# A change to a kernel

A Trainium2 kernel in raw Bass. Each change is traced through the code before it is run; then its result is given, and at the end why.

## The inputs

The reference program's inputs, by name, type and shape:

~~~text
x: float32 [1, 1024, 128]
ctx_1024: float32 [1, 6404, 128]
g_xattn: float32 [1]
g_ffn: float32 [1]
L0_xattn_Wq: float32 [128, 128]
L0_xattn_Wkv: float32 [16, 128]
L0_xattn_Wc: float32 [128, 128]
L0_ffn_rW1: float32 [128, 512]
L0_ffn_rb1: float32 [512]
L0_ffn_rW2: float32 [512, 512]
L0_ffn_rb2: float32 [512]
L0_ffn_rW3: float32 [512, 8]
L0_ffn_rb3: float32 [8]
L0_ffn_eW1: float32 [8, 128, 512]
L0_ffn_eb1: float32 [8, 512]
L0_ffn_eW2: float32 [8, 512, 128]
L0_ffn_eb2: float32 [8, 128]
~~~

## The kernel

This version passes the check below. Parts that the changes do not touch are left out, as marked.

~~~python
from contextlib import ExitStack
import concourse.bass as bass
from concourse import mybir
F32 = mybir.dt.float32
F32R = mybir.dt.float32r
BF16 = mybir.dt.bfloat16
U32 = mybir.dt.uint32
ALU = mybir.AluOpType
ACT = mybir.ActivationFunctionType
AX = mybir.AxisListType
P = 128
D = 128
TOK = 1024
NT = TOK // P
M = 6404
PAIRS = M // 2
NKV = -(-PAIRS // P)
TAIL = PAIRS - (NKV - 1) * P
H, DH = 16, 8
HALF = 512
NL = TOK // HALF
SCALE = 1.0 / (DH ** 0.5)
EPS = 1e-5
HID = 4 * D
KH = HID // P
E, TOPK = 8, 2
CAP = int(TOK / E * 1.25)
SLOTS = E * CAP
NS = SLOTS // P
NG, GH = 4, 4
RS = 32
W = 256
NQ = TOK // W
TQ = W // P
HB = HALF // W
NCH = 8
CH_ENDS = [2 * -(-PAIRS * (c + 1) // (2 * NCH)) for c in range(NCH)]
CHUNKS = [(0 if c == 0 else CH_ENDS[c - 1], CH_ENDS[c]) for c in range(NCH)]
CHUNK = max(e - b for b, e in CHUNKS)
MID = CHUNKS[NCH // 2][0]
NKG = -(-PAIRS // HALF)
LOWEST = -3.0e38
SEARCHED = NT - 2
STEP = CHUNKS[1][1] - CHUNKS[1][0]
LEAD = 5
FAR = 16384.0
def program(nc, x, ctx_mem, g_xattn, g_ffn, Wq, Wkv, Wc, rW1, rb1, rW2, rb2, rW3, rb3, eW1, eb1, eW2, eb2, out):
    kv = ctx_mem.rearrange("a m d -> (a m) d")
    kv_pairs = ctx_mem.rearrange("a (r two) d -> (a r) (two d)", two=2)
    xf = x.rearrange("a l d -> (a l) d")
    outf = out.rearrange("a l d -> (a l) d")
    with ExitStack() as stack:
        def sb(name, shape, dt=F32):
            return stack.enter_context(nc.sbuf_tensor(name, shape, dt))
        def sem(name):
            return stack.enter_context(nc.semaphore(name))
        ps = stack.enter_context(nc.psum_tensor("ps", [P, 8 * HALF], F32))
        def bank(b, n=1):
            return ps[:, b * HALF:(b + n) * HALF]
        ident = sb("ident", [P, P])
# ... lines 61 to 64 left out
        C_WQ, C_WC, C_WKV, C_B, C_ROW = 0, 128, 256, 272, 320
# ... lines 66 to 76 left out
        rw1_sb = sb("rw1_sb", [P, HID])
        rw2_sb = sb("rw2_sb", [P, KH, HID])
        rw3_sb = sb("rw3_sb", [P, KH, E])
# ... lines 80 to 85 left out
        def sba(name, shape, dt=F32):
            return attention.enter_context(nc.sbuf_tensor(name, shape, dt))
        kv_nat = sba("kv_nat", [P, NKV, 2, D])
        shared = sba("shared", [P, 4 * PAIRS], F32R)
# ... lines 90 to 98 left out
        q_rows = sba("q_rows", [P, NG, TOK], F32R)
        with ExitStack() as early:
            gain = early.enter_context(nc.sbuf_tensor("gain", [P, 3, CHUNK], F32))
            q_nat = early.enter_context(nc.sbuf_tensor("q_nat", [P, NT, D], F32))
            sel_hi = early.enter_context(nc.sbuf_tensor("sel_hi", [P, H, RS], F32R))
            sel_lo = early.enter_context(nc.sbuf_tensor("sel_lo", [P, H, RS], F32R))
            pick_p = early.enter_context(nc.sbuf_tensor("pick_p", [P, NT, P], BF16))
# ... lines 106 to 150 left out
        ge = sba("ge", [P, 8])
        k_low = sba("k_low", [P, 1])
        k_sgn = sba("k_sgn", [P, 1])
        k_one = sba("k_one", [P, 1])
        v_ext = sba("v_ext", [P, NT, RS])
        mx = sba("mx", [P, NT, H])
        nm_hi = shared[0:H, 0:TOK]
        nm_lo = shared[0:H, TOK:2 * TOK]
        kd_a = shared[:, 2 * TOK:2 * TOK + HALF]
        chosen = kd_blk[:].bitcast(F32)[:, 0:2, 0:CHUNK]
        m_rows = [nc.dram_tensor(f"m_rows{i}", [P * NCH, CHUNK], F32) for i in range(SEARCHED)]
        kv_flat = kv_nat[:].rearrange("p t two d -> p (t two d)")
        m_all = (kv_flat[:, 0:PAIRS], kv_flat[:, PAIRS:2 * PAIRS])
        probs = kv_flat[:, 0:8 * W].rearrange("p (a j l) -> p a j l", a=2, j=GH)
        av = kv_flat[:, 8 * W:16 * W].rearrange("p (a g l) -> p a g l", a=2, g=NG)
        mem = kv_flat[:, 16 * W:16 * W + TOK].rearrange("p (t d) -> p t d", t=NT)
        memT = kv_flat[:, 16 * W + TOK:16 * W + 2 * TOK]
        memT_d = kv_flat[:, 16 * W + 2 * TOK:16 * W + 2 * TOK + HALF]
        rise = kv_flat[:, 16 * W:16 * W + 4 * HALF].rearrange("p (b k) -> p b k", b=4)
# ... lines 170 to 177 left out
        with ExitStack() as hidden:
            h1 = hidden.enter_context(nc.sbuf_tensor("h1", [P, KH, TOK], F32))
            h2 = hidden.enter_context(nc.sbuf_tensor("h2", [P, KH, TOK], F32))
# ... lines 181 to 218 left out
        xn_rows = nc.dram_tensor("xn_rows", [TOK, D], F32)
# ... lines 220 to 230 left out
        s_sc = sem("scores_ready"); s_scd = sem("score_gains_product"); s_rl = sem("gains_ready"); s_qn = sem("q_nat_ready"); s_pair = [sem("pair0_gathered"), sem("pair1_gathered")]; s_kd = sem("pairs_differenced"); s_qnp = sem("q_nat_product"); s_dots = sem("pair_products_ready"); s_kz = sem("key_blocks_zeroed"); s_scu = sem("scores_used"); s_idx = sem("idx_ready")
        s_diag = sem("diag_ready"); s_row = sem("id_row_product"); s_rowc = sem("id_row_copied")
        s_q4 = sem("q_rows_product"); s_qa = sem("q_rows_ready"); s_cr = sem("best_chunk_ready"); s_mst = [sem(f"m_rows_stored{i}") for i in range(SEARCHED)]; s_ch = [sem("chunk0_gathered"), sem("chunk1_gathered")]; s_own = sem("own_row_ready"); s_at = sem("winning_pair_ready"); s_dot = sem("dot_ready"); s_hits = sem("hits_ready")
        s_first = sem("first_ready"); s_slot = sem("slots_product"); s_pk = sem("picks_ready")
        s_rows = sem("rows_product"); s_count = sem("row_count_ready"); s_idxc = sem("row_list_ready")
        s_mem = [sem(f"mem_gathered{j}") for j in range(4)]
        s_mT = sem("mem_transposed"); s_mTs = sem("memT_copied"); s_mkv = sem("mkv_product")
        s_ka = sem("keys_rounded"); s_kb = sem("mkv_ready"); s_md = sem("memT_differences"); s_kdp = sem("key_differences_product"); s_kda = sem("key_differences_rounded"); s_kdb = sem("key_difference_blocks"); s_p1d = sem("rises_product"); s_p1r = sem("rises_ready")
        s_p1 = sem("logits_for_max_ready"); s_p1u = sem("logits_for_max_used")
        s_nmrow = [sem(f"minus_max_row{L}") for L in range(NQ)]
        s_lg = sem("logits_ready"); s_ex = sem("probs_ready"); s_avd = sem("av_done"); s_avc = sem("av_copied")
        s_avT = sem("av_transposed"); s_att = sem("att_ready"); s_attT = sem("att_transposed"); s_attTs = sem("attT_copied")
        s_wc = sem("projected"); s_x1 = sem("x1_ready")
        s_dve = sem("dve_step"); s_dveb = sem("dve_attention_step"); s_pool = sem("pool_step")
        s_h1 = sem("h1_products"); s_h1s = sem("h1_ready"); s_h2 = sem("h2_products"); s_h2s = sem("h2_ready")
        s_r = sem("router_logits"); s_m8 = sem("router_sorted"); s_e8 = sem("router_exp")
        s_mask = sem("mask_ready"); s_pos = sem("positions_ready"); s_tok = sem("token_numbers_ready")
        s_xst = sem("xn_rows_stored"); s_pb = sem("place_picks_ready"); s_iw = sem("info_weights_ready"); s_pw = sem("weight_picks_ready"); s_inw = sem("info_weights_product"); s_in = sem("info_product")
        s_tokr = sem("slot_rows_ready"); s_rt = [sem(f"routed_gathered{t}") for t in range(NS)]
        s_dT = sem("routed_transposed"); s_dTs = sem("dT_copied")
# ... lines 251 to 255 left out
        KV_PIECE = 5
# ... lines 257 to 260 left out
        def item_of(e, k):
            return KH * e + k + turned_for[e].stop
        def item_of_turn(t):
            e = next(e for e in range(E) if t in turned_for[e])
            return KH * e + t
        combine_at = lambda i: ((0, 1, 2, 7)[i // 2] * HALF + (i % 2) * 2 * D)
        def turned_by(c):
            return 2 * -(-CHUNKS[c][1] // HALF)
        def turns_at(c):
            upto = [4, 6, 8, 10, 11, 13, 2 * NKG, 2 * NKG]
            return range(upto[c - 1], upto[c])
        def max_jobs(T):
            units = H // (2 if T <= 4 else 1)
            jobs = []
            for i in range(NT):
                jobs += [(i, u) for u in range(units)]
                if i:
                    jobs.insert(len(jobs) - units + 1, (i - 1, None))
            return jobs + [(NT - 1, None)]
        def by_rise(T, m):
            return max_jobs(T)[m][1] is not None and m in jobs_at(T, -1)
        def place_of(T, m):
            return m % (4 if m in jobs_at(T, -1) else 2)
        def rises_before(T, m):
            return sum(by_rise(T, k) for k in range(m))
        def heads_of(T, unit):
            hu = 2 if T <= 4 else 1
            g, j = divmod(unit * hu, GH)
            return g, j, j + hu
        def max_turns(T):
            jobs = max_jobs(T)
            return [jobs.index((TQ * (q + 1) - 1, None)) + 1 for q in range(NQ)]
        def jobs_at(T, step):
            n, steps = len(max_jobs(T)), NQ * NG * T
            def upto(x):
                return min(n, max_turns(T)[0] + LEAD + -(-(x + 1) * n // steps))
            return range(0 if step < 0 else upto(step - 1), upto(step))
        HIDDEN_AT = {0: [(1, 0)], 1: [(1, 1), (1, 2)], 2: [(1, 3)], 4: [(2, 0)], 6: [(2, 1)], 8: [(2, 2)]}
        def by_count(eng, emit):
            with eng.register("rows_" + str(eng.engine).split(".")[-1]) as reg:
                eng.wait_ge(s_count, 1)
                eng.reg_load(reg, n_rows[0:1, 0:1])
                n = eng.snap(reg, min_val=1, max_val=TOK)
                with eng.If(n <= 3 * P):
                    emit(3)
                with eng.Else():
                    with eng.If(n <= 4 * P):
                        emit(4)
                    with eng.Else():
                        emit(NT)
        @block.sync
        def _(sp):
# ... lines 313 to 318 left out
                             rows.rearrange("(t p) d -> p t d", p=P)).then_inc(s_kv[j], 16)
            sp.dma_start(kv_nat[0:TAIL, NKV - 1].rearrange("p two d -> p (two d)"),
                         kv_pairs[(NKV - 1) * P:PAIRS, :]).then_inc(s_kv[5], 16)
            for i in range(SEARCHED):
                for c in range(NCH):
                    sp.wait_ge(s_scu, i * NCH + c + 1)
                    sp.dma_start(m_rows[i].rearrange("(p c) k -> p c k", c=NCH)[:, c, :],
                                 m_all[i % 2][:, c * STEP:c * STEP + CHUNK]).then_inc(s_mst[i], 16)
            def minus_max_rows(T):
                for q, done in enumerate(max_turns(T)):
                    sp.wait_ge(s_p1u, done)
                    cols = slice(q * W, (q + 1) * W)
                    for r, src in ((3 * DH, nm_hi), (3 * DH + 1, nm_lo)):
                        sp.dma_start(q_rows[r:P:RS, :, cols].bitcast(F32), src[:, cols].bitcast(F32)
                                     ).then_inc(s_nmrow[q], 16)
                    if q == 0:
                        sp.dma_start(rw1_sb[:], rW1).then_inc(s_w, 16)
                        sp.dma_start(rw2_sb[:], rW2.rearrange("(k p) n -> p k n", p=P)).then_inc(s_w, 16)
                        sp.dma_start(rw3_sb[:], rW3.rearrange("(k p) n -> p k n", p=P)).then_inc(s_w, 16)
                        sp.dma_start(ew1_sb[:], eW1.rearrange("e c h -> c e h")).then_inc(s_w, 16)
                    if q == 1:
                        sp.dma_start(ew2_sb[:], eW2.rearrange("e (k p) c -> p e k c", p=P)).then_inc(s_w, 16)
            by_count(sp, minus_max_rows)
            for half in range(NL):
                sp.wait_ge(s_xn, NT + 4 * (half + 1))
                sp.dma_start(xn_rows[half * HALF:(half + 1) * HALF, :].rearrange("(t p) d -> p t d", p=P),
                             xn[:, 4 * half:4 * half + 4, :]).then_inc(s_xst, 16)
            for c in range(NT // 2):
                sp.wait_ge(s_fin, 2 * c + 2)
                sp.dma_start(outf[2 * c * P:2 * (c + 1) * P, :].rearrange("(t p) d -> p t d", p=P),
                             fin[:, 2 * c:2 * c + 2, :]).then_inc(s_out, 16)
            sp.wait_ge(s_out, 16 * NT // 2)
        @block.gpsimd
        def _(pool):
            n = [0]
            def link(ins):
                n[0] += 1
                ins.then_inc(s_pool, 1)
                pool.wait_ge(s_pool, n[0])
# ... lines 358 to 369 left out
            for j in range(6):
                pool.wait_ge(s_kv[j], 16)
                r, tiles = (P, slice(j * KV_PIECE, (j + 1) * KV_PIECE)) if j < 5 else (TAIL, slice(NKV - 1, NKV))
                pool.tensor_tensor(kv_nat[0:r, tiles, 1, :], kv_nat[0:r, tiles, 1, :], kv_nat[0:r, tiles, 0, :],
                                   ALU.subtract).then_inc(s_kd, 1)
            link(pool.iota(iota8_i[:], pattern=[[1, E]], base=0, channel_multiplier=0))
            pool.tensor_copy(iota8[:], iota8_i[:]).then_inc(s_const, 1)
# ... lines 377 to 402 left out
            def gather_chunk(i):
                b2 = i % 2
                pool.wait_ge(s_cr, i + 1)
                pool.wait_ge(s_mst[i], 16 * NCH)
                pool.indirect_dma_start(out=chosen[:, b2, :], out_offset=None, in_=m_rows[i][:, :],
                                        in_offset=bass.IndirectOffsetOnAxis(ap=chunk_row[:, b2:b2 + 1], axis=0)
                                        ).then_inc(s_ch[b2], 16)
            def gather_pair(i):
                b2 = i % 2
                pool.wait_ge(s_at, i + 1)
                pool.indirect_dma_start(out=pair[:, b2, :], out_offset=None, in_=kv_pairs,
                                        in_offset=bass.IndirectOffsetOnAxis(ap=at[:, b2:b2 + 1], axis=0)
                                        ).then_inc(s_pair[b2], 16)
            def products_of(i):
                b2 = i % 2
                pool.wait_ge(s_pair[b2], 16 * (i // 2 + 1))
                link(pool.tensor_tensor(pair[:, b2, D:], pair[:, b2, D:], pair[:, b2, 0:D], ALU.subtract))
                pool.wait_ge(s_qn, i // 4 + 1)
                pool.tensor_tensor(pair[:, b2, 0:D], pair[:, b2, D:], q_nat[:, i, :], ALU.mult).then_inc(s_dots, 1)
            def index_of(i):
                link(pool.tensor_copy(at_f[:], at[:, i % 2:i % 2 + 1]))
                pool.wait_ge(s_dot, i + 1)
                link(pool.tensor_scalar(odd[:], dot[:, i % 2:i % 2 + 1], 0.0, None, ALU.is_gt))
                link(pool.tensor_scalar(idxf[:, i:i + 1], at_f[:], 2.0, odd[:, 0:1], ALU.mult, ALU.add))
                if i:
                    pool.wait_ge(s_row, i)
                pool.tensor_scalar(diag[:], ident[:], idxf[:, i:i + 1], None, ALU.mult).then_inc(s_diag, 1)
            def own_row(i):
                pool.wait_ge(s_rowc, i + 1)
                if i:
                    pool.wait_ge(s_hits, i)
                pool.tensor_tensor(own[:], id_row[:, i * P:(i + 1) * P], not_earlier[:], ALU.add).then_inc(s_own, 1)
            def first_of(i):
                pool.wait_ge(s_hits, i + 1)
                link(pool.tensor_tensor(hits_a[:, i:i + 1], hits_a[:, i:i + 1], hits_b[:, i:i + 1], ALU.add))
                link(pool.tensor_scalar(first[:, i:i + 1], hits_a[:, i:i + 1], 0.0, None, ALU.is_equal))
                pool.tensor_tensor(seen_f[:, i + 1:i + 2], seen_f[:, i:i + 1], first[:, i:i + 1], ALU.add
                                   ).then_inc(s_first, 1)
                pool.wait_ge(s_first, i + 1)
# ... lines 442 to 463 left out
            def gather(T):
                pool.wait_ge(s_idxc, 1)
                for t in range(T):
                    if t >= 4:
                        pool.wait_ge(s_mT, t - 3)
                    pool.indirect_dma_start(out=mem[:, t, :], out_offset=None, in_=kv,
                                            in_offset=bass.IndirectOffsetOnAxis(ap=row_u[:, t:t + 1], axis=0)
                                            ).then_inc(s_mem[t % 4], 16)
                    if t == 2:
                        pool.memset(k_blk[:].bitcast(F32)[:, :, 0:T * P], 0.0).then_inc(s_kz, 1)
# ... lines 474 to 484 left out
                link(pool.tensor_scalar(tile_of[:, k * NT:(k + 1) * NT], tok1[:], tok1[:, 0:1], 1.0 / P,
                                        ALU.subtract, ALU.mult))
            link(pool.tensor_copy(iota1_b[:], iota1[:]))
            pool.sem_inc(s_tok, 1)
            link(pool.iota(tok1_i[:], pattern=[[1, TOK]], base=1, channel_multiplier=0))
            pool.tensor_copy(tok1_row[:], tok1_i[:]).then_inc(s_tok, 1)
            pool.wait_ge(s_xst, 16 * NL)
            pool.wait_ge(s_tokr, 1)
            for t in range(NS):
                pool.indirect_dma_start(out=routed[:, t, :], out_offset=None, in_=xn_rows[:, :],
                                        in_offset=bass.IndirectOffsetOnAxis(ap=tok_row[:, t:t + 1], axis=0)
                                        ).then_inc(s_rt[t], 16)
        @block.scalar
        def _(act):
            act.dma_start(wq_nat[:], Wq).then_inc(s_wql, 16)
            act.dma_start(wkv_nat[:], Wkv).then_inc(s_small, 16)
            act.dma_start(wc_nat[:], Wc).then_inc(s_small, 16)
            act.dma_start(bias_nat[0:E * KH, :], eb1.rearrange("e (k p) -> (e k) p", p=P)).then_inc(s_small, 16)
            act.dma_start(bias_nat[E * KH:E * KH + KH, :], rb1.rearrange("(k p) -> k p", p=P)).then_inc(s_small, 16)
# ... lines 504 to 509 left out
            act.copy(consts[:, 0:D], ps[:, 3 * HALF:3 * HALF + D]).then_inc(s_cs, 1)
            def round_kv(jobs):
                for k in jobs:
                    g, part = divmod(k, 2)
                    act.wait_ge(s_kvT, k + 1)
                    cols = slice(g * HALF, min((g + 1) * HALF, PAIRS))
                    act.copy(kvt_hi[part][:, cols], ps[:, (6 + part) * HALF:(6 + part) * HALF + cols.stop - cols.start]
                             ).then_inc(s_khi, 1)
            def copy_turned(half):
                act.wait_ge(s_xT, half + 1)
                act.copy(xnT[:, half * HALF:(half + 1) * HALF], bank(q_bank[half])).then_inc(s_xTs, 1)
            def round_q(half):
                act.wait_ge(s_qp, half + 1)
                act.copy(q_hi[:, half * HALF:(half + 1) * HALF], bank(q_bank[half])).then_inc(s_qhi, 1)
            def copy_q_nat(half):
                act.wait_ge(s_qnp, half + 1)
                act.copy(q_nat[:, 4 * half:4 * half + 4, :], bank(6).rearrange("p (t e) -> p t e", t=4)).then_inc(s_qn, 1)
# ... lines 527 to 531 left out
            def index_row(i):
                act.wait_ge(s_row, i + 1)
                act.copy(id_row[:, i * P:(i + 1) * P], ps[:, 6 * HALF:6 * HALF + P]).then_inc(s_rowc, 1)
            def side_jobs(i):
                g, half = (i - 1) // NL, (i - 1) % NL
                act.wait_ge(s_q4, i)
                act.copy(q_rows[:, g, half * HALF:(half + 1) * HALF], bank(7)).then_inc(s_qa, 1)
            for i in range(NT):
                for c, (start, end) in enumerate(CHUNKS):
# ... lines 541 to 558 left out
                if i == 0:
# ... lines 560 to 569 left out
                    for r in (0, 2):
                        act.copy(sel_hi[:, :, r * DH:(r + 1) * DH], head_dims).then_inc(s_cs, 1)
                    act.copy(sel_lo[:, :, DH:2 * DH], head_dims).then_inc(s_cs, 1)
            side_jobs(NT)
            index_row(NT - 2)
            index_row(NT - 1)
            def hidden_rows(layer, half, k):
                src, done, to, c = ((s_h1, s_h1s, h1, C_B + E * KH) if layer == 1 else
                                    (s_h2, s_h2s, h2, C_B + E * KH + KH))
                n = KH * half + k
                act.wait_ge(src, n + 1)
                act.activation(to[:, k, half * HALF:(half + 1) * HALF], bank(n % 4), ACT.Relu,
                               bias=consts[:, c + k:c + k + 1]).then_inc(done, 1)
            def attention_act(T):
                for t in range(T + 1):
# ... lines 585 to 598 left out
                def rise_of(m):
                    if by_rise(T, m):
                        act.wait_ge(s_p1d, rises_before(T, m) + 1)
                        w = (2 if T <= 4 else 1) * T * P // 2
                        b = (2 * place_of(T, m) + 1) * HALF
                        act.activation(rise[:, place_of(T, m), 0:w], ps[:, b:b + w], ACT.Relu).then_inc(s_p1r, 1)
                for m in jobs_at(T, -1):
                    rise_of(m)
                def copy_av(group):
                    q, g = divmod(group, NG)
                    act.wait_ge(s_avd, (group + 1) * T)
                    if q >= 2:
                        act.wait_ge(s_avT, TQ * (q - 1))
                    act.copy(av[:, q % 2, g, :], ps[:, 6 * HALF:6 * HALF + W]).then_inc(s_avc, 1)
                for period in range(1, NQ + 2):
                    for s in range(steps):
# ... lines 615 to 617 left out
                        if period >= 2 and s >= 3 and (s - 3) % 4 == 0 and (s - 3) // 4 < TQ:
                            act.wait_ge(s_attT, TQ * (period - 2) + (s - 3) // 4 + 1)
                            act.copy(attT[:], ps[:, 7 * HALF:7 * HALF + P]).then_inc(s_attTs, 1)
                        take = jobs_at(T, (period - 1) * steps + s) if period <= NQ else ()
# ... lines 622 to 672 left out
        def _(dve):
            n = [0]
            def link(ins):
                n[0] += 1
                ins.then_inc(s_dve, 1)
                dve.wait_ge(s_dve, n[0])
            def normalise(src, tiles, phase):
                dve.wait_ge(s_rstd, phase)
                for i in tiles:
                    dve.tensor_scalar(xn[:, i, :], src[:, i, :], mv[:, i, 0:1], rstd[:, i:i + 1],
                                      ALU.subtract, ALU.mult).then_inc(s_xn, 1)
# ... lines 684 to 697 left out
            def kvt_lows(jobs):
                for k in jobs:
                    g, part = divmod(k, 2)
                    dve.wait_ge(s_khi, k + 1)
                    cols = slice(g * HALF, min((g + 1) * HALF, PAIRS))
                    dve.tensor_tensor(kvt_lo[part][:, cols], ps[:, (6 + part) * HALF:(6 + part) * HALF + cols.stop - cols.start],
                                      kvt_hi[part][:, cols], ALU.subtract).then_inc(s_klo, 1)
            def low_q(half):
                dve.wait_ge(s_qhi, half + 1)
                cols = slice(half * HALF, (half + 1) * HALF)
                dve.tensor_tensor(q_lo[:, cols], bank(q_bank[half]), q_hi[:, cols], ALU.subtract).then_inc(s_qlo, 1)
# ... lines 709 to 711 left out
            def dot_of(i):
                dve.wait_ge(s_dots, i + 1)
                dve.tensor_reduce(dot[:, i % 2:i % 2 + 1], pair[:, i % 2, 0:D], AX.X, ALU.add).then_inc(s_dot, 1)
            def hits_of(i):
                if i:
                    dve.wait_ge(s_diag, i + 1)
                    dve.wait_ge(s_rowc, i)
                    dve.wait_ge(s_hits, i)
                    dve.tensor_scalar(junk[:, P:P + i * P], id_row[:, 0:i * P], idxf[:, i:i + 1], 0.0, ALU.is_equal,
                                      ALU.add, accum_out=hits_a[:, i:i + 1])
                dve.wait_ge(s_own, i + 1)
                dve.tensor_scalar(junk[:, 0:P], own[:], idxf[:, i:i + 1], 0.0, ALU.is_equal, ALU.add,
                                  accum_out=hits_b[:, i:i + 1]).then_inc(s_hits, 1)
            def best_of(i, c):
                if i < SEARCHED:
                    return best[:, i % 2, 0, c:c + 1]
                return best[:, i % 2, 1 + c // 4, c % 4:c % 4 + 1]
            def find_in_chunk(i):
                b2 = i % 2
                dve.wait_ge(s_ch[b2], 16 * (i // 2 + 1))
                link(dve.max_index(at8[:, b2, 0, :], best8[:, b2, 0, :], chosen[:, b2, :]))
                dve.scalar_tensor_tensor(out=at[:, b2:b2 + 1], in0=chunk8[:, b2, 0:1], scalar=float(STEP),
                                         in1=at8[:, b2, 0, 0:1], op0=ALU.mult, op1=ALU.add).then_inc(s_at, 1)
            for i in range(NT):
                b2 = i % 2
                for c, (start, end) in enumerate(CHUNKS):
# ... lines 738 to 745 left out
                    dve.tensor_tensor_reduce(out=m_all[b2][:, start:end], in0=ps[:, b:b + end - start],
                                             in1=gain[:, m % 3, 0:end - start], scale=1.0, scalar=LOWEST,
                                             op0=ALU.add, op1=ALU.max, accum_out=best_of(i, c)).then_inc(s_scu, 1)
                    if c == 2 and i >= 2:
                        dot_of(i - 2)
# ... lines 751 to 790 left out
            dve.wait_ge(s_row, i)
            dve.tensor_scalar(diag[:], ident[:], idxf[:, i:i + 1], None, ALU.mult).then_inc(s_diag, 1)
            link(dve.tensor_scalar(junk[:, P:P + i * P], id_row[:, 0:i * P], idxf[:, i:i + 1], 0.0, ALU.is_equal,
                                   ALU.add, accum_out=hits_a[:, i:i + 1]))
# ... lines 795 to 830 left out
            def attention_dve(T):
                n = [0]
                def link(ins):
                    n[0] += 1
                    ins.then_inc(s_dveb, 1)
                    dve.wait_ge(s_dveb, n[0])
# ... lines 837 to 869 left out
                def max_job(m):
                    i, unit = jobs[m]
                    dve.wait_ge(s_p1, m + 1)
                    if unit is not None and by_rise(T, m):
                        dve.wait_ge(s_p1r, rises_before(T, m) + 1)
                        g, j0, j1 = heads_of(T, unit)
                        for j in range(j0, j1):
                            b, k = 2 * place_of(T, m) * HALF + (j - j0) * hk, slice((j - j0) * hk, (j - j0 + 1) * hk)
                            last = dve.tensor_tensor_reduce(out=rise[:, place_of(T, m), k], in0=ps[:, b:b + hk],
                                                            in1=rise[:, place_of(T, m), k], scale=1.0, scalar=LOWEST,
                                                            op0=ALU.add, op1=ALU.max,
                                                            accum_out=mx[:, i, NG * j + g:NG * j + g + 1])
                        last.then_inc(s_p1u, 1)
                    elif unit is not None:
                        g, j0, j1 = heads_of(T, unit)
                        if hu == 2:
                            sc = bank(2 * place_of(T, m), 2).rearrange("p (h k) -> p h k", h=2)[:, :, 0:T * P]
                            to = mx[:, i, :].rearrange("p (j g) -> p j g", j=GH)[:, j0:j1, g]
                        else:
                            sc, to = bank(2 * place_of(T, m), 2), mx[:, i, NG * j0 + g:NG * j0 + g + 1]
                        dve.tensor_reduce(to, sc, AX.X, ALU.max).then_inc(s_p1u, 1)
                    else:
                        c = slice(i * P, (i + 1) * P)
                        mt = ps[0:H, 2 * place_of(T, m) * HALF:2 * place_of(T, m) * HALF + P]
                        link(dve.tensor_scalar(nm_hi[:, c], mt, -1.0, None, ALU.mult))
                        dve.scalar_tensor_tensor(out=nm_lo[:, c], in0=mt, scalar=-1.0, in1=nm_hi[:, c].bitcast(F32),
                                                 op0=ALU.mult, op1=ALU.subtract).then_inc(s_p1u, 1)
                for m in jobs_at(T, -1):
                    max_job(m)
                for period in range(1, NQ + 2):
                    for s in range(steps):
# ... lines 901 to 926 left out
            for half in range(NL):
# ... lines 928 to 932 left out
                for i in range(4 * half, 4 * half + 4):
                    n[0] += 1
                    dve.max(m8[:, i, :], r8[:, i, :]).then_inc(s_dve, 1)
                dve.wait_ge(s_dve, n[0])
                dve.tensor_tensor(below_top[:, t, :], m8[:, t, :], m8[:, t, 0:1].broadcast_to([P, 4, 8]), ALU.subtract
# ... lines 938 to 992 left out
            link(dve.scalar_tensor_tensor(out=info[:, 0, :], in0=info_id[:, 1, :], scalar=float(P), in1=info_id[:, 0, :],
                                          op0=ALU.mult, op1=ALU.add))
            dve.tensor_scalar(tok_row[:], info[:, 0, :], -1.0, 0.0, ALU.add, ALU.max).then_inc(s_tokr, 1)
            link(dve.tensor_copy(weight_b[:, 0], weight[:]))
            link(dve.tensor_tensor(weight_r[:, 0], weight[:], weight_b[:, 0], ALU.subtract))
# ... lines 998 to 1011 left out
            for e in range(E + 2):
# ... lines 1013 to 1019 left out
                if e >= 2 and e - 2 in groups:
                    rows_done += len(done_with[e - 2])
                    dve.wait_ge(s_eh, rows_done)
                    for k, t in enumerate(done_with[e - 2]):
                        dve.scalar_tensor_tensor(out=eo[:, t, 1, :], in0=ps[:, 6 * HALF + k * P:6 * HALF + (k + 1) * P],
                                                 scalar=info[:, 1, t:t + 1], in1=eo[:, t, 0, :].bitcast(F32),
                                                 op0=ALU.mult, op1=ALU.subtract).then_inc(s_eo, 1)
            def out_rows(c):
                t, b = slice(2 * c, 2 * c + 2), combine_at(2 * c)
                low = ps[:, b:b + HALF].rearrange("p (t k d) -> p t k d", t=2, k=2)[:, :, 1, :]
                dve.wait_ge(s_acc, c + 1)
                dve.tensor_tensor(fin[:, t, :], low, acc[:, t, :], ALU.add).then_inc(s_fin, 2)
# ... lines 1032 to 1040 left out
        def _(pe):
# ... lines 1042 to 1059 left out
            def turn_x(half):
                pe.wait_ge(s_xn, 4 * (half + 1))
                for t in range(4):
                    last = pe.transpose(ps[:, q_bank[half] * HALF + t * P:q_bank[half] * HALF + (t + 1) * P],
                                        xn[:, 4 * half + t, :], ident[:])
                last.then_inc(s_xT, 1)
            def project_q(half):
                pe.wait_ge(s_xTs, half + 1)
                pe.matmul(bank(q_bank[half]), consts[:, C_WQ:C_WQ + D], xnT[:, half * HALF:(half + 1) * HALF],
                          start=True, stop=True).then_inc(s_qp, 1)
            def project_q_nat(half):
                pe.wait_ge(s_qlo, half + 1)
                for t in range(4):
                    last = pe.matmul(ps[:, 6 * HALF + t * P:6 * HALF + (t + 1) * P],
                                     xnT[:, half * HALF + t * P:half * HALF + (t + 1) * P], consts[:, C_WQ:C_WQ + D],
                                     start=True, stop=True)
                last.then_inc(s_qnp, 1)
# ... lines 1077 to 1085 left out
            def small_operands():
                pe.wait_ge(s_const, 2)
                pe.wait_ge(s_small, 16 * 9)
                pe.wait_ge(s_klo, 2 * NKG)
                pe.transpose(ps[:, b7 + C_WC:b7 + C_WC + D], wc_nat[:], ident[:])
                pe.transpose(ps[:, b7 + C_WKV:b7 + C_WKV + 2 * DH], wkv_nat[:], ident[0:2 * DH, 0:2 * DH])
                nb = E * KH + 2 * KH + E
                pe.transpose(ps[:, b7 + C_B:b7 + C_B + nb], bias_nat[:], ident[0:nb, 0:nb])
                pe.matmul(ps[:, b7 + C_ROW:b7 + C_ROW + 10], ones[0:1, :], row10[:], start=True, stop=True
                          ).then_inc(s_cT, 1)
            def keep_clock(b, n, some):
                for _ in range(n):
                    pe.matmul(bank(b), some[:], some[:].unsqueeze(1).broadcast_to([P, 4, P]), start=True, stop=True)
            def index_row(i):
                pe.wait_ge(s_diag, i + 1)
                if i:
                    pe.wait_ge(s_rowc, i)
                else:
                    pe.wait_ge(s_qn, NL)
                pe.matmul(ps[:, 6 * HALF:6 * HALF + P], ones[:], diag[:], start=True, stop=True).then_inc(s_row, 1)
            def side_jobs(i):
                g, half = (i - 1) // NL, (i - 1) % NL
                heads, cols = slice(GH * g, GH * (g + 1)), slice(half * HALF, (half + 1) * HALF)
                pe.wait_ge(s_cs, 7)
                pe.wait_ge(s_qlo, half + 1)
                if i >= 2:
                    pe.wait_ge(s_qa, i - 1)
                pe.matmul(bank(7), sel_hi[:, heads, :].rearrange("p j r -> p (j r)"), q_hi[:, cols], start=True, stop=False)
                pe.matmul(bank(7), sel_lo[:, heads, :].rearrange("p j r -> p (j r)"), q_lo[:, cols], start=False, stop=True
                          ).then_inc(s_q4, 1)
            for i in range(NT):
                q_h, q_l = q_hi[:, i * P:(i + 1) * P], q_lo[:, i * P:(i + 1) * P]
                for c, (start, end) in enumerate(CHUNKS):
# ... lines 1119 to 1127 left out
                    for part, done in ((1, s_scd), (0, s_sc)):
# ... lines 1129 to 1132 left out
                        pe.matmul(o, q_h, lo, start=False, stop=False)
                        pe.matmul(o, q_l, hi, start=False, stop=True).then_inc(done, 1)
                    if c == 2 and i >= 1:
                        side_jobs(i)
# ... lines 1137 to 1182 left out
            def turn_xn(half):
                pe.wait_ge(s_xn, NT + 4 * (half + 1))
                for t in range(4):
                    last = pe.transpose(ps[:, (4 + half) * HALF + t * P:(4 + half) * HALF + (t + 1) * P],
                                        xn[:, 4 * half + t, :], ident[:])
                last.then_inc(s_xT, 1)
            def attention_pe(T):
                for t in range(T + 1):
                    if t < T:
                        pe.wait_ge(s_mem[t % 4], 16 * (t // 4 + 1))
                        if t >= 2:
                            pe.wait_ge(s_mTs, t - 1)
                        pe.transpose(ps[:, (t % 2) * HALF:(t % 2) * HALF + P], mem[:, t, :], ident[:]).then_inc(s_mT, 1)
                    if t:
                        k = t - 1
# ... lines 1198 to 1218 left out
                def weigh(u):
                    group, t = divmod(u, T)
                    pe.wait_ge(s_ex, (GH // HB) * (u + 1))
                    if t == 0 and group:
                        pe.wait_ge(s_avc, group)
                    for j in range(GH):
                        last = pe.matmul(ps[RS * j:RS * (j + 1), 6 * HALF:6 * HALF + W], v_ext[:, t, :],
                                         probs[:, u % 2, j, :], start=(t == 0), stop=(t == T - 1),
                                         skip_group_check=True)
                    last.then_inc(s_avd, 1)
                def max_job(m):
                    i, unit = jobs[m]
                    opening = len(jobs_at(T, -1))
                    if m < opening:
                        if m >= 4:
                            pe.wait_ge(s_p1u, m - 3)
                    else:
                        pe.wait_ge(s_p1u, max(opening, m - 1))
                    if unit is None:
                        pe.wait_ge(s_p1u, m if m == len(jobs) - 1 else m - 1)
                        pe.transpose(ps[0:H, 2 * place_of(T, m) * HALF:2 * place_of(T, m) * HALF + P], mx[:, i, :], ident[:]
                                     ).then_inc(s_p1, 1)
                        return
                    g, j0, j1 = heads_of(T, unit)
                    if by_rise(T, m):
                        for b, keys, done in ((2 * place_of(T, m) + 1, kd_blk, s_p1d), (2 * place_of(T, m), k_blk, s_p1)):
                            o = ps[:, b * HALF:b * HALF + hu * hk].rearrange("p (j k) -> p j k", j=hu)
                            pe.matmul(o, q_rows[:, g, i * P:(i + 1) * P], keys[:, j0:j1, 0:hk], start=True, stop=True
                                      ).then_inc(done, 1)
                        return
                    for j in range(j0, j1):
                        for c in range(0, T * P, HALF):
                            w = min(HALF, T * P - c)
                            b = 2 * place_of(T, m) + j - j0 + c // HALF
                            last = pe.matmul(ps[:, b * HALF:b * HALF + w], q_rows[:, g, i * P:(i + 1) * P],
                                             k_blk[:, j, c:c + w], start=True, stop=True)
                    last.then_inc(s_p1, 1)
                for m in jobs_at(T, -1):
                    max_job(m)
                for period in range(1, NQ + 2):
                    for s in range(steps):
                        take = jobs_at(T, (period - 1) * steps + s) if period <= NQ else ()
                        for m in take[:1]:
                            max_job(m)
                        if period <= NQ:
                            q = period - 1
                            g, t = divmod(s, T)
                            if s == 0:
                                pe.wait_ge(s_nmrow[q], 32)
                            if period == 1 and s == 0:
                                pe.wait_ge(s_p1u, len(jobs_at(T, -1)))
                            for b in range(GH // HB):
                                if n >= 2:
                                    pe.wait_ge(s_ex, n - 1)
                                for j in range(b * HB, (b + 1) * HB):
                                    col = (4 + n % 2) * HALF + (j - b * HB) * W
                                    last = pe.matmul(ps[:, col:col + W], k_blk[:, j, t * P:(t + 1) * P],
# ... lines 1276 to 1283 left out
                        if period == NQ + 1 and s == 0:
                            turn_xn(0)
                            pe.wait_ge(s_w, 16 * 5)
                            pe.wait_ge(s_p1u, len(jobs))
                            pe.wait_ge(s_nmrow[NQ - 1], 32)
                            pe.wait_ge(s_xTs, NL + 1)
                        if period >= 2 and s >= 1 and (s - 1) // 4 < TQ:
                            i = TQ * (period - 2) + (s - 1) // 4
                            part = (s - 1) % 4
                            if part == 0:
                                pe.wait_ge(s_avc, NG * (period - 1))
                                if i:
                                    pe.wait_ge(s_x1, i)
# ... lines 1297 to 1300 left out
                            elif part == 1:
                                pe.wait_ge(s_att, i + 1)
                                pe.transpose(ps[:, b7:b7 + P], att[:], ident[:]).then_inc(s_attT, 1)
                            elif part == 2:
                                pe.wait_ge(s_attTs, i + 1)
# ... lines 1306 to 1316 left out
            def router_products(tiles):
                for i in tiles:
                    pe.wait_ge(s_h2s, KH * (i // 4 + 1))
                    for c in range(KH):
                        o = (6 + i // 4) * HALF + (i % 4) * E
                        last = pe.matmul(ps[:, o:o + E], h2[:, c, i * P:(i + 1) * P],
                                         rw3_sb[:, c, :], start=(c == 0), stop=(c == KH - 1))
                    last.then_inc(s_r, 1)
# ... lines 1325 to 1343 left out
            def slot_free(item):
                if item >= 2:
                    before = item - 2
                    e = next(e for e in range(E) if before < KH * (e + 1) + turned_for[e].stop)
                    first = KH * e + turned_for[e].start
                    if before - first < len(turned_for[e]):
                        pe.wait_ge(s_dTs, turned_for[e].start + before - first + 1)
                    else:
                        pe.wait_ge(s_e1s, before - turned_for[e].stop + 1)
            def turn_routed(e):
                for t in turned_for[e]:
                    pe.wait_ge(s_rt[t], 16)
                    slot_free(item_of_turn(t))
                    b = (3 + item_of_turn(t) % 2) * HALF
                    pe.transpose(ps[:, b:b + P], routed[:, t, :], ident[:]).then_inc(s_dT, 1)
            turn_routed(0)
            rows_done = 0
# ... lines 1361 to 1405 left out
_INS = ['x', 'ctx_1024', 'g_xattn', 'g_ffn', 'L0_xattn_Wq', 'L0_xattn_Wkv', 'L0_xattn_Wc', 'L0_ffn_rW1', 'L0_ffn_rb1',
        'L0_ffn_rW2', 'L0_ffn_rb2', 'L0_ffn_rW3', 'L0_ffn_rb3', 'L0_ffn_eW1', 'L0_ffn_eb1', 'L0_ffn_eW2', 'L0_ffn_eb2']
def kernel(**inputs):
# ... lines 1409 to 1414 left out
    for name in _INS:
        a = _np.ascontiguousarray(inputs[name])
        arrays[f"in_{name}_dram"] = a
        args.append(nc.dram_tensor(f"in_{name}_dram", a.shape, _mybir.dt.from_np(a.dtype), kind="ExternalInput").ap())
    args.append(nc.dram_tensor("out_0_dram", (1, TOK, D), _mybir.dt.float32, kind="ExternalOutput").ap())
# ... lines 1420 to 1423 left out
~~~

## The check

Each version is built for the chip and then run in the instruction-level simulator with its race detector on. The run must end, and the outputs must be finite and agree with the reference within bounds. A version can fail by a data race, a semaphore race, a deadlock, NaN or inf, wrong values, a read of memory that it has not written, or a refusal by the build. The simulator fills memory that was never written with NaN and refuses most reads of bytes that still belong to an earlier tile. The race detector takes semaphore waits and drains, with what follows from them, as order. Queue order serves between TensorE's matmuls and transposes, except in the row-tile case below; on another engine it does not order a compute instruction's write after an earlier compute instruction's read, whatever the distance. It also counts as data races, when nothing orders them, two engines on one PSUM bank and 32-partition quadrant, reads included; two matmuls from different row tiles of one tiling mode into one bank and quadrant; and two Pool instructions in which different Q7 cores both read or both write the same 16 partitions, the cores being counted from each operand's start partition. A wait on an engine's compute instruction covers its earlier compute instructions. Most reads of SBUF or PSUM bytes last written under another tensor's name are refused, padding included.

## Change 1, to the kernel above

~~~diff
--- before.py
+++ after.py
@@ -42,7 +42,7 @@
 LOWEST = -3.0e38
 SEARCHED = NT - 2
 STEP = CHUNKS[1][1] - CHUNKS[1][0]
-LEAD = 5
+LEAD = 6
 FAR = 16384.0
 def program(nc, x, ctx_mem, g_xattn, g_ffn, Wq, Wkv, Wc, rW1, rb1, rW2, rb2, rW3, rb3, eW1, eb1, eW2, eb2, out):
     kv = ctx_mem.rearrange("a m d -> (a m) d")
@@ -157,6 +157,8 @@
         nm_hi = shared[0:H, 0:TOK]
         nm_lo = shared[0:H, TOK:2 * TOK]
         kd_a = shared[:, 2 * TOK:2 * TOK + HALF]
+        nmg_hi = shared[0:GH, 3 * TOK:4 * TOK]
+        nmg_lo = shared[0:GH, 4 * TOK:5 * TOK]
         chosen = kd_blk[:].bitcast(F32)[:, 0:2, 0:CHUNK]
         m_rows = [nc.dram_tensor(f"m_rows{i}", [P * NCH, CHUNK], F32) for i in range(SEARCHED)]
         kv_flat = kv_nat[:].rearrange("p t two d -> p (t two d)")
@@ -237,6 +239,7 @@
         s_mT = sem("mem_transposed"); s_mTs = sem("memT_copied"); s_mkv = sem("mkv_product")
         s_ka = sem("keys_rounded"); s_kb = sem("mkv_ready"); s_md = sem("memT_differences"); s_kdp = sem("key_differences_product"); s_kda = sem("key_differences_rounded"); s_kdb = sem("key_difference_blocks"); s_p1d = sem("rises_product"); s_p1r = sem("rises_ready")
         s_p1 = sem("logits_for_max_ready"); s_p1u = sem("logits_for_max_used")
+        s_nmgroup = [sem(f"minus_max_row_of_group{g}") for g in range(NG)]
         s_nmrow = [sem(f"minus_max_row{L}") for L in range(NQ)]
         s_lg = sem("logits_ready"); s_ex = sem("probs_ready"); s_avd = sem("av_done"); s_avc = sem("av_copied")
         s_avT = sem("av_transposed"); s_att = sem("att_ready"); s_attT = sem("att_transposed"); s_attTs = sem("attT_copied")
@@ -271,14 +274,30 @@
             return range(upto[c - 1], upto[c])
         def max_jobs(T):
             units = H // (2 if T <= 4 else 1)
-            jobs = []
-            for i in range(NT):
-                jobs += [(i, u) for u in range(units)]
-                if i:
-                    jobs.insert(len(jobs) - units + 1, (i - 1, None))
-            return jobs + [(NT - 1, None)]
+            jobs, due = [], []
+            for g in range(NG):
+                for i in range(TQ):
+                    for u in range(g * units // NG, (g + 1) * units // NG):
+                        jobs += [(i, u)] + due
+                        due = []
+                if g == 0:
+                    jobs.append((-1, None))
+                else:
+                    due = [(-1 - g, None)]
+            for i in range(TQ, NT):
+                for u in range(units):
+                    jobs += [(i, u)] + due
+                    due = []
+                due = [(i, None)]
+            return jobs + due
+        def done_for(T, m):
+            jobs = max_jobs(T)
+            i = jobs[m][0]
+            mine = [k for k, (tile, unit) in enumerate(jobs) if unit is not None and
+                    (tile == i if i >= 0 else tile < TQ and heads_of(T, unit)[0] == -1 - i)]
+            return max(mine) + 1
         def by_rise(T, m):
-            return max_jobs(T)[m][1] is not None and m in jobs_at(T, -1)
+            return max_jobs(T)[m][1] is not None and max_jobs(T)[m][0] < TQ
         def place_of(T, m):
             return m % (4 if m in jobs_at(T, -1) else 2)
         def rises_before(T, m):
@@ -287,13 +306,17 @@
             hu = 2 if T <= 4 else 1
             g, j = divmod(unit * hu, GH)
             return g, j, j + hu
+        def group_turns(T):
+            return [max_jobs(T).index((-1 - g, None)) + 1 for g in range(NG)]
         def max_turns(T):
             jobs = max_jobs(T)
-            return [jobs.index((TQ * (q + 1) - 1, None)) + 1 for q in range(NQ)]
+            return {q: jobs.index((TQ * (q + 1) - 1, None)) + 1 for q in range(1, NQ)}
         def jobs_at(T, step):
-            n, steps = len(max_jobs(T)), NQ * NG * T
+            per, turns = NG * T, max_turns(T)
+            due = [group_turns(T)[0] + LEAD] + [turns[q] for q in range(1, NQ)] + [len(max_jobs(T))]
             def upto(x):
-                return min(n, max_turns(T)[0] + LEAD + -(-(x + 1) * n // steps))
+                q, r = divmod(x + 1, per)
+                return due[q] + -(-(due[q + 1] - due[q]) * min(r, per - 2) // (per - 2)) if q < NQ else due[NQ]
             return range(0 if step < 0 else upto(step - 1), upto(step))
         HIDDEN_AT = {0: [(1, 0)], 1: [(1, 1), (1, 2)], 2: [(1, 3)], 4: [(2, 0)], 6: [(2, 1)], 8: [(2, 2)]}
         def by_count(eng, emit):
@@ -325,18 +348,23 @@
                     sp.dma_start(m_rows[i].rearrange("(p c) k -> p c k", c=NCH)[:, c, :],
                                  m_all[i % 2][:, c * STEP:c * STEP + CHUNK]).then_inc(s_mst[i], 16)
             def minus_max_rows(T):
-                for q, done in enumerate(max_turns(T)):
+                for g, done in enumerate(group_turns(T)):
+                    sp.wait_ge(s_p1u, done)
+                    for r, src in ((3 * DH, nmg_hi), (3 * DH + 1, nmg_lo)):
+                        sp.dma_start(q_rows[r:P:RS, g, 0:W].bitcast(F32), src[:, g * W:(g + 1) * W].bitcast(F32)
+                                     ).then_inc(s_nmgroup[g], 16)
+                sp.dma_start(rw1_sb[:], rW1).then_inc(s_w, 16)
+                sp.dma_start(rw2_sb[:], rW2.rearrange("(k p) n -> p k n", p=P)).then_inc(s_w, 16)
+                sp.dma_start(rw3_sb[:], rW3.rearrange("(k p) n -> p k n", p=P)).then_inc(s_w, 16)
+                for q, done in max_turns(T).items():
                     sp.wait_ge(s_p1u, done)
                     cols = slice(q * W, (q + 1) * W)
                     for r, src in ((3 * DH, nm_hi), (3 * DH + 1, nm_lo)):
                         sp.dma_start(q_rows[r:P:RS, :, cols].bitcast(F32), src[:, cols].bitcast(F32)
                                      ).then_inc(s_nmrow[q], 16)
-                    if q == 0:
-                        sp.dma_start(rw1_sb[:], rW1).then_inc(s_w, 16)
-                        sp.dma_start(rw2_sb[:], rW2.rearrange("(k p) n -> p k n", p=P)).then_inc(s_w, 16)
-                        sp.dma_start(rw3_sb[:], rW3.rearrange("(k p) n -> p k n", p=P)).then_inc(s_w, 16)
+                    if q == 1:
                         sp.dma_start(ew1_sb[:], eW1.rearrange("e c h -> c e h")).then_inc(s_w, 16)
-                    if q == 1:
+                    if q == 2:
                         sp.dma_start(ew2_sb[:], eW2.rearrange("e (k p) c -> p e k c", p=P)).then_inc(s_w, 16)
             by_count(sp, minus_max_rows)
             for half in range(NL):
@@ -491,6 +519,8 @@
             pool.wait_ge(s_xst, 16 * NL)
             pool.wait_ge(s_tokr, 1)
             for t in range(NS):
+                if t >= 3:
+                    pool.wait_ge(s_dT, t - 2)
                 pool.indirect_dma_start(out=routed[:, t, :], out_offset=None, in_=xn_rows[:, :],
                                         in_offset=bass.IndirectOffsetOnAxis(ap=tok_row[:, t:t + 1], axis=0)
                                         ).then_inc(s_rt[t], 16)
@@ -888,6 +918,12 @@
                         else:
                             sc, to = bank(2 * place_of(T, m), 2), mx[:, i, NG * j0 + g:NG * j0 + g + 1]
                         dve.tensor_reduce(to, sc, AX.X, ALU.max).then_inc(s_p1u, 1)
+                    elif i < 0:
+                        c = slice((-1 - i) * W, -i * W)
+                        mt = ps[0:GH, 2 * place_of(T, m) * HALF:2 * place_of(T, m) * HALF + W]
+                        link(dve.tensor_scalar(nmg_hi[:, c], mt, -1.0, None, ALU.mult))
+                        dve.scalar_tensor_tensor(out=nmg_lo[:, c], in0=mt, scalar=-1.0, in1=nmg_hi[:, c].bitcast(F32),
+                                                 op0=ALU.mult, op1=ALU.subtract).then_inc(s_p1u, 1)
                     else:
                         c = slice(i * P, (i + 1) * P)
                         mt = ps[0:H, 2 * place_of(T, m) * HALF:2 * place_of(T, m) * HALF + P]
@@ -1235,7 +1271,14 @@
                     else:
                         pe.wait_ge(s_p1u, max(opening, m - 1))
                     if unit is None:
-                        pe.wait_ge(s_p1u, m if m == len(jobs) - 1 else m - 1)
+                        pe.wait_ge(s_p1u, done_for(T, m))
+                        if i < 0:
+                            b = 2 * place_of(T, m) * HALF
+                            for k in range(TQ):
+                                mine = mx[:, k, :].rearrange("p (j g) -> p j g", j=GH)[:, :, -1 - i]
+                                last = pe.transpose(ps[0:GH, b + k * P:b + (k + 1) * P], mine, ident[:])
+                            last.then_inc(s_p1, 1)
+                            return
                         pe.transpose(ps[0:H, 2 * place_of(T, m) * HALF:2 * place_of(T, m) * HALF + P], mx[:, i, :], ident[:]
                                      ).then_inc(s_p1, 1)
                         return
@@ -1263,7 +1306,9 @@
                         if period <= NQ:
                             q = period - 1
                             g, t = divmod(s, T)
-                            if s == 0:
+                            if q == 0 and t == 0:
+                                pe.wait_ge(s_nmgroup[g], 32)
+                            elif s == 0:
                                 pe.wait_ge(s_nmrow[q], 32)
                             if period == 1 and s == 0:
                                 pe.wait_ge(s_p1u, len(jobs_at(T, -1)))
~~~

### Trace

1. Hunks in order.
- `LEAD` goes from 5 to 6.
- `nmg_hi`/`nmg_lo` are added on `shared[0:GH]`, columns 3072..4095 and 4096..5119.
- Four semaphores `s_nmgroup` are added.
- `max_jobs` is reordered, `done_for` is added, and `by_rise` now covers tiles 0 and 1.
- `group_turns` is added; `max_turns` becomes a dict for q 1..3; `jobs_at` is re-spaced.
- SP stores the group rows and shifts the weight loads.
- Pool holds the `routed` gathers on `s_dT`.
- DVE gets a group branch.
- PE gets group transposes and waits on `done_for`.
- PE waits on `s_nmgroup[g]` in period 1.

2. Job list for T=3 (H=16, so 8 units, 2 per group). Indices 0-3 are (0,0),(0,1),(1,0),(1,1); 4 is (-1,None); 5-8 are group 1; 9 is (0,4); 10 is (-2,None); 11-13; 14 is (0,6); 15 is (-3,None); 16-18; 19 is (2,0); 20 is (-4,None). Then 29 is (2,None), 38 is (3,None), 56 is (5,None) and 73 is (7,None), so n=74. `group_turns` = 5, 11, 16, 21; `max_turns` = {1:39, 2:57, 3:74}.

3. Schedule for T=3: per=12, `due` = 11, 39, 57, 74, 74, five entries for indices 0..4. The opening is jobs 0..10. upto(0)=11+ceil(2.8)=14, upto(5)=28, upto(8)=37, upto(9)=39, and the last is 74. It is monotone and complete.

4. Does PE wait on a group whose job it has not issued? PE waits at s=T*g.
- T=3: group 1 needs 11 (opening), group 2 needs 16 against 28, group 3 needs 21 against 37.
- T=4: per=16; before s=4, 8 and 12, upto gives 19, 27 and 35 against 11, 16 and 21.
- T=8: 16 units; the group jobs are at 8, 18, 27 and 36, and (3,None) is at 70, so due is 15, 71. Before s=8, 16 and 24, upto gives 30, 45 and 60 against 19, 28 and 37.

Each is satisfied. For q>=1, `min(r, per - 2)` reaches the due value two steps before the period ends, ahead of `s_nmrow[q]`.

5. PE transposes. `pe.wait_ge(s_p1u, done_for(T, m))`: m=4 waits 4, m=10 waits 9, m=29 waits 28, m=73 waits 73. Each is at most m, so DVE can reach it without job m, and it covers all writers of the `mx` columns read. `[:, :, -1 - i]` gives columns NG*j+g, which `accum_out` wrote. The two outputs take columns b..b+255 of one bank on partitions 0..3. At m=10, DVE may be writing group 2 columns of the same tile from job 9; these interleave with group 1 columns but share no bytes.

6. Bank reuse. Opening places m%4 use banks 0..7, and job m waits `m - 3`, so m-4 is finished. Job 11 waits max(11,10)=11, so the whole opening is used; place 1 gives banks 2 and 3. Job 13 waits 12, so job 11 is used. Logits in banks 4 and 5 start after `pe.wait_ge(s_p1u, len(jobs_at(T, -1)))`. ScalarE reads the odd bank and DVE the even one, so those two do not share a bank.

7. Are rises outside the opening served? `by_rise` is now true for 11, 12, 13, 14, 16, 17 and 18. DVE waits `s_p1r >= rises_before + 1`, and ScalarE must call `rise_of` in the loop. The printed ScalarE loop computes `take = jobs_at(...)`, but what follows, like most of the rest of that loop, is left out. The unchanged act code already has that range at each step, and no printed line shows it failing to call `rise_of`. The question stays an unseen risk and no fault follows from it.

8. Rise slots. Act writes `rise[:, place]` for m after `s_p1d`, whose matmul waited `s_p1u >= m - 1`; DVE job m-2 had finished reading. That orders the write after the read by semaphores, not by queue. Columns 4096..6143 of `kv_flat` lie beyond `probs` (0..2047) and `av` (2048..4095). Widths are 384 for T=3 and 512 for T=4 and T=8, each within one slot and one bank. Other views in the omitted lines cannot be checked.

9. Group rows. For i=-1, c is 0:256; for i=-4, 768:1024. DVE writes `nmg_hi`, waits through `link`, then writes `nmg_lo` with `s_p1u`. SP waits `done`, so both are present. Source partition j goes to `q_rows[24+32j, g, 0:256]`; the old source used partition 4j+g with the same head order, so values match. Both operands are [4,256]. `shared` has 12808 columns and `kd_a` ends at 2560, so no printed view other than the spent key halves overlaps. Their reads precede the jobs on PE's in-order matmul stream, and DVE waits `s_p1`.

10. Does the DMA into `q_rows` race with max products? Tiles 0 and 1 of group g all come before the group job, and `s_p1u` at its turn proves them finished. Later max jobs read other groups or columns from 256 up. The logits wait for 32 on a semaphore owned by that group, fed by exactly two DMAs, so intermediate counts cannot satisfy it. The max products still see the earlier contents of rows 24 and 25.

11. `nm_hi` columns 0..255 are no longer written, and SP now reads only q>=1, from column 256. `s_nmrow[0]` has no printed waiter left: the branch `if q == 0 and t == 0` takes s==0 first, and at q=0 `elif s == 0` is never reached.

12. Weight loads are still five increments of 16 on `s_w`: three after the groups, ew1 at q=1, ew2 at q=2. PE waits 16*5 in period 5. SP's waits 39, 57 and 74 do not depend on that wait, so no cycle arises.

13. Pool: gather t waits `s_dT >= t - 2`, so t=3 needs one transpose and t=9 needs seven. PE transposes t in ascending order, and the own waits of transpose t-3 are on `s_rt[t-3]` and slots of earlier items. Gather 3 has gathers 0..2 already issued, and gather 9 needs transpose 6. No cycle appears; nothing on Pool follows this loop.

14. Deadlock among PE, ScalarE and DVE at T=3, step 0: PE issues 11, then the logits. Its handling of 12 and 13 is partly left out, but job 13's wait of 12 needs rise 11, whose product is already issued. Nothing printed makes rise 11 depend on a later product.

15. Semaphores grow by four; the printed ones number roughly a hundred. The SBUF additions are views only.

16. Weighing: the printed counts, banks and orderings close. The riskiest new access is the loop reuse of `rise`, closed by `pe.wait_ge(s_p1u, max(opening, m - 1))`. The remaining doubt is the omitted ScalarE handling of `take` and any hidden aliases. The forecast is a pass.

Verdict before the run: it passes the check (chance of passing: 77 in 100).

### Result

The version passed the check. It also gave the right result on a Trainium2 chip.

## Why change 1 passed

A near version deadlocked:

~~~text
DeadlockException: Deadlock detected!
simulate(): machine quiescent with 29 timeline(s) still parked — deadlock:
  core 0 I-1115: parked on SemWait { wait: SyncWait { sync_type: semaphore, id: 186, ant_name: Some("logits_ready"), wait_mode: sem_ge_imm, wait_value: Some(25), wait_reg: None }, receive_overhead_ns: 8 }
  core 0 I-178: parked on SemWait { wait: SyncWait { sync_type: semaphore, id: 177, ant_name: Some("logits_for_max_used"), wait_mode: sem_ge_imm, wait_value: Some(39), wait_reg: None }, receive_overhead_ns: 0 }
[cut]
~~~

From that version to this one:

~~~diff
--- before.py
+++ after.py
@@ -313,7 +313,9 @@
             return {q: jobs.index((TQ * (q + 1) - 1, None)) + 1 for q in range(1, NQ)}
         def jobs_at(T, step):
-            n, steps = len(max_jobs(T)), NQ * NG * T
+            per, turns = NG * T, max_turns(T)
+            due = [group_turns(T)[0] + LEAD] + [turns[q] for q in range(1, NQ)] + [len(max_jobs(T))]
             def upto(x):
-                return min(n, group_turns(T)[0] + LEAD + -(-(x + 1) * n // steps))
+                q, r = divmod(x + 1, per)
+                return due[q] + -(-(due[q + 1] - due[q]) * min(r, per - 2) // (per - 2)) if q < NQ else due[NQ]
             return range(0 if step < 0 else upto(step - 1), upto(step))
         HIDDEN_AT = {0: [(1, 0)], 1: [(1, 1), (1, 2)], 2: [(1, 3)], 4: [(2, 0)], 6: [(2, 1)], 8: [(2, 2)]}
~~~

The easiest place to break was the pacing of max jobs against the PE stream. At the start of period 2, PE runs `pe.wait_ge(s_nmrow[q], 32)`. SP feeds that only after `s_p1u` reaches `max_turns(T)[1]`. The jobs that raise `s_p1u` come from the same PE stream, so they must be issued before that wait. This rule comes from the code.

With T=3 the new order has 74 jobs, and (3, None) is job 38, so SP needs 39. The opening is now only 5+6=11 jobs. The near version's even spacing gives 11+ceil(12·74/48)=30 jobs before step 12. That step adds at most one more before the wait, so PE waits on SP and SP waits on jobs PE has not issued.

The message fits: one instruction is parked on `logits_for_max_used` at 39, likely SP's. Another is parked on `logits_ready` at 25, likely ScalarE's. Twelve steps of two logits products give 24, and the 25th belongs to step 12.

The new `due` list with `min(r, per - 2)` makes `upto(9)` equal 39, two steps before the period ends. The kernel before the change was protected by a larger opening, 19+5=24: it had issued 24+18=42 jobs by then and needed 37.

The trace in hindsight. The forecast was right. Steps 3 and 4 decided it: `due` = 11, 39, 57, 74, 74, with the due value reached "two steps before the period ends, ahead of `s_nmrow[q]`". That is what the near version lacked. Step 16 ranked the reuse of `rise` as riskiest instead, although the near version broke on pacing. 

Steps 7 and 14 rested on left-out ScalarE and PE lines that handle `take`. Steps 8 and 9 left hidden or spent views of `kv_flat` and `shared` partly open. For the run made, the pass settles that the rises outside the opening are served and that no alias spoils the values. The message fits T=3; branches with other T are not shown by it.

To carry over. When jobs interleaved into an engine's stream are reordered or the opening batch shrinks, recount at each period start how many jobs that engine has issued before it waits on a result that another engine releases only after a given job. Even spacing over the total does not guarantee those intermediate counts.
